# A change to a kernel

A Trainium2 kernel in raw Bass. Each change is traced through the code before it is run; then its result is given, and at the end why.

## The inputs

From the reference program:

~~~python
kernel_name = 'mk_audio_tower_d1_tok_audfeat512_r4_466a31'
~~~

The reference program's inputs, by name, type and shape:

~~~text
x: float32 [8, 750, 128]
L0_tok_W1: float32 [128, 512]
L0_tok_b1: float32 [512]
L0_tok_W2: float32 [512, 512]
L0_tok_b2: float32 [512]
L0_tok_W3: float32 [512, 1]
L0_tok_b3: float32 [1]
L0_attn_norm_w: float32 [1, 1, 128]
L0_attn_w_qkv: float32 [128, 1536]
L0_attn_mem_kv: float32 [2, 8, 64, 8]
L0_attn_w_out: float32 [512, 128]
L0_attn_b_out: float32 [128]
L0_attn_out_norm_w: float32 [1, 1, 128]
L0_ffn_switch_w: float32 [16, 128]
L0_ffn_switch_b: float32 [16]
L0_ffn_expert_w: float32 [16, 128, 128]
L0_ffn_expert_b: float32 [16, 128]
~~~

## The kernel

This version passes the check below. Parts that the changes do not touch are left out, as marked.

~~~python
from contextlib import ExitStack
import numpy as np
import concourse.bass as bass
from concourse import mybir
F32 = mybir.dt.float32
F32R = mybir.dt.float32r
BF16 = mybir.dt.bfloat16
U32 = mybir.dt.uint32
I32 = mybir.dt.int32
ALU = mybir.AluOpType
ACT = mybir.ActivationFunctionType
AX = mybir.AxisListType
class Counted:
    def __init__(self, sem, per):
        self.sem, self.per = sem, per
    def count(self, b, k):
        return b * self.per + k
def after(eng, counted, b, k):
    eng.wait_ge(counted.sem, counted.count(b, k))
def audio_tower(nc, x, x_t, W1, b1, W2, b2, W3, b3, norm_w, w_qkv, mem_kv, w_out, b_out, out_norm_w,
                switch_t, switch_b, expert_t, expert_b, mem_v, out):
    B, T, C = x.shape
    H = W1.shape[1]
    G = T // 2
    GJ = G // TP
    HK = H // 128
    HALF = T // 2
    HP = HALF + 1
    HEADS, D = mem_kv.shape[1], mem_kv.shape[2]
    NM = mem_kv.shape[3]
    HID = HEADS * D
# ... lines 32 to 34 left out
    TOKS = [slice(a, min(a + 128, G)) for a in range(0, G, 128)]
    KJ = len(KEYS)
    MEM = G - TOKS[-1].start
    E = switch_t.shape[1]
    CAP = int(1.2 * B * G / E)
    SLOT_ROWS = B - 2
    N = SLOT_ROWS * G
    TS = 120
    ROOM = 2 * TS
    SLOTS = E * ROOM
    EPS = 1e-5
    ROOT_C = float(C) ** 0.5
    LAST = B - 1
    PRIOR = B - 2
# ... lines 49 to 51 left out
    with ExitStack() as ctx:
        def sb(name, shape, dt=F32):
            return ctx.enter_context(nc.sbuf_tensor(name, shape, dt))
        def counted(name, per):
# ... lines 56 to 62 stand in the diff
        psC = [ctx.enter_context(nc.psum_tensor(f"psC{i}", [128, 512], F32)) for i in range(4)]
        ident = sb("ident", [128, 128])
# ... lines 65 to 68 left out
        tri_b = sb("tri_b", [TP, TP], BF16)
        neg_g = sb("neg_g", [TP, G])
# ... lines 71 to 77 stand in the diff
        b1c = sb("b1c", [128, HK])
        b2_all = sb("b2r", [128, H])
        b2r = b2_all[0:TP]
# ... lines 81 to 86 stand in the diff
        wo = sb("wo", [128, HEADS // 2, C])
        bor = sb("bor", [TP, C])
# ... lines 89 to 103 left out
        xTh = sb("xTh", [C, 2, HP], F32R); xTl = sb("xTl", [C, 2, HP], F32R)
        h1 = sb("h1", [128, HK, 2, HP])
        h1h = sb("h1h", [128, HK, 2, HP], F32R); h1l = sb("h1l", [128, HK, 2, HP], F32R)
        h2b = sb("h2b", [TP, 4, H])
        z = sb("z", [TP, TJ])
        sg = sb("sg", [TP, 3, TJ])
# ... lines 110 to 125 left out
        Wqf = qa[:].rearrange("p j d -> p (j d)")
# ... lines 127 to 149 left out
        rm = sb("rm", [TP, GJ])
# ... lines 151 to 153 left out
        rp = sb("rp", [TP, GJ])
        cnt = sb("cnt", [TP, GJ + 1, E], BF16)
# ... lines 156 to 162 stand in the diff
        base = basef[0:TP]
        W2f = basef[:].rearrange("p j c -> p (j c)")[:, 0:HK * H].rearrange("p (k n) -> p k n", k=HK)
        ck = sb("ck", [TP, B * GJ])
        idx_g = sb("idx_g", [TP, B * GJ], U32)
        sx_a = ewf[0:TS]
        sx_b = h2b[0:TS].rearrange("p k n -> p (k n)").rearrange("p (e c) -> p e c", e=E)
        ya = h1[0:TS].rearrange("p k i t -> p (k i t)")[:, 0:E * C].rearrange("p (e c) -> p e c", e=E)
# ... lines 170 to 181 left out
        last_only = [t[:, i * G:(i + 1) * G] for t in wide for i in range(t.shape[1] // G)][0:E]
        ring = [t[:].rearrange("p j c -> p (j c)")[:, i * G:(i + 1) * G] for t in (xt_all, xs_all, dx_all) for i in range(2)] + [b2_all[:, 0:G], W3_all[:, 0:G]]
# ... lines 184 to 190 stand in the diff
        s_csel = sem("s_csel")
        s_ones = sem("s_ones")
        s_prep = sem("s_prep")
# ... lines 194 to 196 left out
        c_x = counted("c_x", 32); c_xs = counted("c_xs", 16)
        c_xt = [counted(f"c_xt{i}", 16) for i in range(2)]; c_xth = counted("c_xth", 2); c_xtl = counted("c_xtl", 2)
        c_dx = counted("c_dx", 1)
        c_l1 = counted("c_l1", 8); c_g1 = counted("c_g1", 8); c_h1h = counted("c_h1h", 2); c_h1l = counted("c_h1l", 2)
        c_l2 = counted("c_l2", 6); c_b2 = counted("c_b2", 6); c_g2 = counted("c_g2", 6); c_z = counted("c_z", 6)
# ... lines 202 to 212 left out
        c_qt = counted("c_qt", 3); c_qtc = counted("c_qtc", 3)
        c_ctx = counted("c_ctx", 1); c_cbd = counted("c_cbd", 1)
        c_m = counted("c_m", 1); c_rk = counted("c_rk", 1); c_ms = counted("c_ms", 1)
        c_fin = counted("c_fin", 1); c_o = counted("c_o", 1); c_ss = counted("c_ss", 3); c_rs2 = counted("c_rs2", 1); c_rt2 = counted("c_rt2", 1); c_rt3 = counted("c_rt3", 1); c_ro = counted("c_ro", 1)
        c_on = counted("c_on", 1); c_h2 = counted("c_h2", 1)
        c_bn2 = counted("c_bn2", 3); c_mv2 = counted("c_mv2", 1); c_var2 = counted("c_var2", 1); c_rs3 = counted("c_rs3", 1); c_xf = counted("c_xf", 1)
        c_xft = counted("c_xft", 1); c_xfc = counted("c_xfc", 1); c_lg = counted("c_lg", 1); c_lb = counted("c_lb", 1)
# ... lines 220 to 226 stand in the diff
        s_ext = sem("s_ext"); s_exc = sem("s_exc"); s_ey = sem("s_ey"); s_ya = sem("s_ya"); s_yb = sem("s_yb"); s_yd = sem("s_yd")
        s_yst = sem("s_yst"); s_yg = [sem(f"s_yg{b}") for b in range(SLOT_ROWS)]
        s_res = sem("s_res"); s_out = sem("s_out"); s_tail = sem("s_tail")
        s_rmw = {b: sem(f"s_rmw{b}") for b in (PRIOR, LAST)}; s_rmt = {b: sem(f"s_rmt{b}") for b in (PRIOR, LAST)}
# ... lines 231 to 236 stand in the diff
            if row_is(b, PRIOR):
                return psA[1][:, G + 1:]
            return psC[3] if row_is(b, LAST) else psA[0]
        def bank_pos(b):
            return psA[1][:, G + 1 + GJ * E:] if ends(b) else psC[1]
# ... lines 242 to 247 left out
        def row_is(b, row):
            return isinstance(b, int) and b == row
        def ends(b):
            return row_is(b, LAST - 1) or row_is(b, LAST)
# ... lines 252 to 255 left out
        def bank_vq(b, j):
            return psC[1] if row_is(b, LAST) and j == 2 else psC[(2 + j) % 4]
        def bank_v(b, j):
            return psC[(0, 2, 3)[j]] if row_is(b, LAST) else bank_vq(b, j)
        def bank_k(b, p):
            return psC[(0, 2, 3, 1)[p]] if row_is(b, LAST) else psC[(1 + p) % 4]
# ... lines 262 to 268 stand in the diff
        def bank_fold(half):
            return psC[1] if half == 0 else psC[3]
# ... lines 271 to 274 left out
        def half_cols(j):
            c = (j % GJ) * TP
            return j // GJ, slice(c, c + TP)
# ... lines 278 to 295 left out
        def _(sp):
            def load_tokens(b, prev):
                if prev is not None:
                    after(sp, c_dx, prev, 1)
                for p in (slice(0, WIDE), slice(WIDE, TP)):
                    sp.dma_start(xt[p], x[bass.ds(b, 1)].rearrange("o (p j) c -> p (o j) c", j=TJ)[p]).then_inc(c_x.sem, 16)
            def load_next_tokens(b, prev):
                if prev is not None:
                    after(sp, c_dx, prev, 1)
                sp.dma_start(xs[0:TP - 1, 0, :],
                             x[bass.ds(b, 1)].rearrange("o (p j) c -> p (o j) c", j=TJ)[1:TP, 0, :]).then_inc(c_xs.sem, 16)
            def load_turned(b, prev):
                if prev is not None:
                    after(sp, c_xtl, prev, 2)
# ... lines 310 to 320 stand in the diff
            for dst, src in ((b3r[:], b3.partition_broadcast(TP)),
                             (nwc[:], norm_w.rearrange("a b c -> c (a b)")), (Wqf, w_qkv),
# ... lines 323 to 328 left out
                sp.dma_start(dst, src, allow_slow_non_contiguous=True).then_inc(s_wr, 16)
# ... lines 330 to 332 left out
            sp.wait_ge(s_zero, 5)
            sp.dma_start(v[MEM:MEM + NM, KJ - 1, :], mem_v).then_inc(s_mem, 16)
            sp.dma_start(ewT[:], expert_t).then_inc(s_ew, 16)
            sp.dma_start(ewf[0:64].rearrange("p e c -> p (e c)"),
                         expert_b.rearrange("e c -> (e c)").partition_broadcast(64)).then_inc(s_eb, 16)
            for i in range(2):
                rows = SLOTS // 2
                sp.dma_start(slot_x[i * rows:(i + 1) * rows].rearrange("(p r) c -> p r c", p=TS), zero).then_inc(s_zfill, 16)
# ... lines 341 to 347 left out
            sp.wait_ge(s_ebl, 2)
            for i in range(2):
                of = slice(8 * i, 8 * i + 8)
                part = slot_x[0:SLOTS].rearrange("(s e) c -> s e c", e=E)[:, of]
                sp.dma_start(sx_a[:, of, :], part[0:TS]).then_inc(s_sx[i], 16)
                sp.dma_start(sx_b[:, of, :], part[TS:ROOM]).then_inc(s_sx[i], 16)
            for i in range(4):
# ... lines 355 to 358 left out
                sp.dma_start(part[0:TS], ya[:, of, :]).then_inc(s_yst, 16)
                sp.dma_start(part[TS:ROOM], yb[:, of, :]).then_inc(s_yst, 16)
            for n, b in enumerate(ROW_ORDER):
                sp.wait_ge(s_res, n + 1)
                sp.dma_start(out[b].rearrange("(j p) c -> p j c", p=TP)[0:WIDE], yg[b][0:WIDE]).then_inc(s_out, 16)
            sp.wait_ge(s_out, 16 * B)
            sp.wait_ge(s_tail, 16 * B)
        @block.gpsimd
        def _(pool):
# ... lines 368 to 370 left out
            pool.affine_select(out=ident[:], in_=ident[:], compare_op=ALU.not_equal, fill=1.0, base=0,
                               pattern=[[-1, 128]], channel_multiplier=1).then_inc(s_ident, 1)
            pool.memset(xTh[:, :, HALF:HP].bitcast(F32), 0.0).then_inc(s_const, 1)
            pool.memset(xTl[:, :, HALF:HP].bitcast(F32), 0.0).then_inc(s_const, 1)
# ... lines 375 to 382 left out
            pool.affine_select(out=tri[:], in_=ones[0:TP, 0:TP], compare_op=ALU.is_ge, fill=0.0, base=-1,
                               pattern=[[1, TP]], channel_multiplier=-1).then_inc(s_const, 1)
            pool.affine_select(out=tri_b[:], in_=ones_b[:], compare_op=ALU.is_ge, fill=0.0, base=0,
                               pattern=[[1, TP]], channel_multiplier=-1).then_inc(s_const, 1)
            pool.iota(neg_g[:], pattern=[[-1, G]], base=0, channel_multiplier=0,
# ... lines 388 to 395 stand in the diff
            pool.memset(euler[:], float(np.e)).then_inc(s_const, 1)
            pool.memset(sx[:], 0.0).then_inc(s_const, 1)
            pool.memset(parts[:], 1.0 / G).then_inc(s_const, 1)
            pool.memset(cnt[:], 0.0).then_inc(s_const, 1)
            pool.memset(xh[:, 0:1].bitcast(F32), 0.0).then_inc(s_const, 1)
            pool.memset(xl[:, 0:1].bitcast(F32), 0.0).then_inc(s_const, 1)
            pool.wait_ge(s_const, N_CONST)
            def differences(b, prev):
                after(pool, c_x, b, 32)
                after(pool, c_xs, b, 16)
                if prev is not None:
                    after(pool, c_warp, prev, 1)
                pool.tensor_tensor(dx[:, 0:TJ - 1, :], xt[:, 0:TJ - 1, :], xt[:, 1:TJ, :], ALU.subtract)
                pool.tensor_tensor(dx[:, TJ - 1, :], xt[:, TJ - 1, :], xs[:, 0, :], ALU.subtract).then_inc(c_dx.sem, 1)
            def sigmoid_pow(b, prev):
                after(pool, c_nz, b, 1)
                if prev is not None:
                    after(pool, c_s, prev, 1)
                pool.tensor_tensor(sg[:, 1], euler[:], sg[:, 0], ALU.pow).then_inc(c_sig.sem, 1)
# ... lines 415 to 429 left out
            def counts(b, prev):
# ... lines 431 to 435 left out
                for j in range(GJ):
                    after(pool, c_cnt, b, j + 1)
# ... lines 438 to 468 stand in the diff
                if r is not None:
                    scatter(r, before(r))
                if m is not None:
                    differences(m, before(m))
                if f is not None:
                    norm1(f, before(f))
                if k is not None:
                    norm2(k, before(k))
# ... lines 477 to 483 stand in the diff
                                            in_offset=bass.IndirectOffsetOnAxis(ap=idx_g[:, b * GJ + j:b * GJ + j + 1], axis=0),
                                            bounds_check=SLOTS - 1, oob_is_err=True).then_inc(s_yg[b], 16)
            def opening():
                differences(0, None)
                pool.wait_ge(s_const, N_CONST)
                sigmoid_pow(0, None)
                differences(1, 0)
                norm1(0, None)
            def ending():
                sigmoid_pow(PRIOR, PRIOR - 1)
                scatter(PRIOR - 2, PRIOR - 3)
                norm1(PRIOR, PRIOR - 1)
# ... lines 496 to 504 stand in the diff
                counts(PRIOR, PRIOR - 1)
                fetch(0, 0, GJ)
# ... lines 507 to 514 left out
        def _(act):
            def copy(out_, in_):
                return nc.scalar.activation(out_, in_, ACT.Copy)
            def x_hi(b, prev, i):
                after(act, c_xt[i], b, 16)
                if prev is not None:
                    after(act, c_l1, prev, 8)
                copy(xTh[:, i, 0:HALF], xTf[:, i, :]).then_inc(c_xth.sem, 1)
            def gelu1(b, prev, i, k):
                n = i * HK + k
# ... lines 525 to 536 stand in the diff
                nc.scalar.activation(slot, slot, ACT.Gelu).then_inc(c_g2.sem, 1)
            def take_h(b, prev):
                after(act, c_warp, b, 1)
                if prev is not None:
                    after(act, c_xn, prev, 1)
                    after(act, c_hres, prev, 1)
                copy(h[:].rearrange("p j c -> p (j c)"), bank_warp(b)[0:TP, 0:GJ * C]).then_inc(c_h.sem, 1)
            def xn_hi(b, prev):
# ... lines 545 to 547 left out
                copy(xh[:, 1:], bank_xn(b)[:, 0:G]).then_inc(c_xh.sem, 1)
            def take_v(b, prev, j):
# ... lines 550 to 553 left out
                copy(v[0:n, j, :], bank_v(b, j)[0:n, :]).then_inc(c_vc.sem, 1)
            def query_exp(b, j):
                after(act, c_qs, b, j + 1)
                nc.scalar.activation(q[:, j, :], q[:, j, :], ACT.Exp).then_inc(c_qe.sem, 1)
            def memory_keys(b, p):
# ... lines 559 to 564 left out
                copy(bank_k(b, p)[:, 1 + G:1 + NK], mk[:, p, :]).then_inc(c_mk.sem, 1)
# ... lines 566 to 582 left out
                nc.scalar.activation(rs3[:, 1], rs3[:, 0], ACT.Sqrt).then_inc(c_rt3.sem, 1)
            def route_exp(b, prev):
# ... lines 585 to 590 stand in the diff
                    after(act, c_ctx, prev, 1)
                n = KEYS[j].stop - KEYS[j].start
                copy(kT[0:n, j, :], psC[j][0:n, :]).then_inc(c_kta.sem, 1)
            def take_qt(b, prev, n):
# ... lines 595 to 598 left out
                copy(qT[:, j, :, :].rearrange("p a t -> p (a t)"), psC[j][:, 0:PAIRS * TP]).then_inc(c_qtc.sem, 1)
            def take_ctx(b, prev):
# ... lines 601 to 603 left out
                copy(cbd[:].rearrange("p i d -> p (i d)"), psC[0][:, 0:HEADS // 2 * D]).then_inc(c_cbd.sem, 1)
            def take_xft(b, prev):
# ... lines 606 to 608 left out
                copy(xf_turned(b), bank_xf(b)[:, 0:G]).then_inc(c_xfc.sem, 1)
# ... lines 610 to 616 left out
            def upper_biases():
                act.wait_ge(s_eb, 16)
                act.wait_ge(s_zfill, 32)
                copy(eb_parts[0:64], ewf[0:64].rearrange("p e c -> p (e c)")).then_inc(s_ebh, 1)
            def take_tokens(p):
# ... lines 622 to 626 left out
                copy(sxT[:, p % 2, :], psA[0][:, 0:2 * ROOM]).then_inc(s_exc, 1)
            def take_outputs(p):
# ... lines 629 to 632 left out
                pair = slice(2 * p, 2 * p + 2)
                ps = psB[p % 2][0:TS, :].rearrange("p (e c) -> p e c", c=C)
                copy(ya[:, pair, :], ps[:, 0:2, :]).then_inc(s_ya, 1)
                copy(yb[:, pair, :], ps[:, 2:4, :]).then_inc(s_yb, 1)
# ... lines 637 to 702 left out
                if m is not None:
                    gelu2(m, 4)
# ... lines 705 to 713 stand in the diff
                x_hi_next(0)
                gelu1(0, None, 1, 3)
                gelu1(1, 0, 0, 0)
                h1_upper(0, None, 1)
# ... lines 718 to 755 left out
            def ending():
# ... lines 757 to 793 left out
                query_exp(PRIOR, 2)
                key_exp(PRIOR, PRIOR - 1, 2)
# ... lines 796 to 810 stand in the diff
                xn_hi(LAST, PRIOR)
                take_tokens(2)
# ... lines 813 to 853 left out
            act.dma_start(W1f[:], W1).then_inc(s_w1, 16)
            act.dma_start(b1c[:], b1.rearrange("(k p) -> p k", p=128), allow_slow_non_contiguous=True).then_inc(s_b1, 16)
# ... lines 856 to 859 left out
            act.wait_ge(s_b1, 16)
            pipeline(opening, step, ending)
        @block.tensor
        def _(pe):
            mm = nc.tensor.matmul
            def split(ps, wh, wl, mh, ml):
                mm(ps, wh, ml, start=True, stop=False)
                mm(ps, wl, mh, start=False, stop=False)
# ... lines 868 to 877 stand in the diff
                        after(pe, c_g1, prev, 7 + n)
# ... lines 879 to 890 stand in the diff
                    after(pe, c_b2, prev, TJ - 1 + j)
                ps = psB[j % 2][0:TP, :]
                for k in range(HK):
                    hi, lo = h1h[:, k, i, cols], h1l[:, k, i, cols]
                    mm(ps, lo, W2h[:, k, :], start=k == 0, stop=False)
                    mm(ps, hi, W2l[:, k, :], start=False, stop=False)
                    last = mm(ps, hi, W2h[:, k, :], start=False, stop=k == HK - 1)
                last.then_inc(c_l2.sem, 1)
            def sums(b, prev):
                after(pe, c_s, b, 2)
                after(pe, c_scan, b, 1)
                if prev is not None:
                    after(pe, c_ke, prev, PAIRS)
                for col, w in enumerate((tri, parts)):
                    last = mm(psC[3][0:TP, col:col + 1], w[:], pre[:, TJ - 1:TJ], start=True, stop=True)
                last.then_inc(c_cs.sem, 1)
            def warp(b, prev):
                after(pe, c_clip, b, 1)
                after(pe, c_dx, b, 1)
                if row_is(b, LAST):
                    after(pe, c_g1, b, 7)
                    after(pe, c_lb, b - 2, 1)
                elif prev is not None:
                    after(pe, c_qtc, prev, 3)
                for g in range(GJ):
                    for j in range(TJ):
                        last = mm(bank_warp(b)[0:TP, g * C:(g + 1) * C], A[:, j, g * TP:(g + 1) * TP], dx[:, j, :],
                                  start=j == 0, stop=j == TJ - 1)
                last.then_inc(c_warp.sem, 1)
# ... lines 920 to 929 left out
            def values(b, prev, j):
                after(pe, c_xl, b, 1)
                if prev is None:
                    pe.wait_ge(s_prep, N_PREP)
# ... lines 934 to 941 left out
                cols, w = TOKS[j], slice(2 * HID, 3 * HID)
                ps = bank_v(b, j)[0:cols.stop - cols.start, :]
                cols = slice(1 + cols.start, 1 + cols.stop)
                split(ps, xh[:, cols], xl[:, cols], Wqh[:, w], Wql[:, w]).then_inc(c_v.sem, 1)
            def queries(b, prev, j):
# ... lines 947 to 955 left out
                ps = bank_vq(b, j)[0:TP, :]
                cols, w = slice(1 + j * TP, 1 + (j + 1) * TP), slice(0, HID)
                split(ps, xh[:, cols], xl[:, cols], Wqh[:, w], Wql[:, w]).then_inc(c_q.sem, 1)
# ... lines 959 to 1038 left out
            def positions(b, f):
# ... lines 1040 to 1045 left out
                ps = bank_pos(b)[0:TP, 0:GJ * E]
# ... lines 1047 to 1065 left out
            def expert_products(p):
# ... lines 1067 to 1074 left out
                ps, xT = psB[p % 2], sxT[:, p % 2, :]
                bias = eb_parts[:, 2 * p * C:2 * (p + 1) * C].unsqueeze(1).to_broadcast([128, 2, 2 * C])
# ... lines 1077 to 1183 left out
            def opening():
# ... lines 1185 to 1187 left out
                layer1(0, None, 0, 3)
                layer1(0, None, 1, 0)
# ... lines 1190 to 1198 stand in the diff
                setup()
                layer1(1, 0, 0, 3)
                layer2(0, None, 3)
                layer2(0, None, 4)
                layer2(0, None, 5)
# ... lines 1204 to 1226 left out
            def ending():
# ... lines 1228 to 1258 left out
                layer2(LAST, PRIOR, 3)
# ... lines 1260 to 1262 left out
                keys(PRIOR, PRIOR - 1, 2)
                layer2(LAST, PRIOR, 4)
# ... lines 1265 to 1279 stand in the diff
                expert_tokens(1)
                xn_transposed(LAST, PRIOR)
# ... lines 1282 to 1360 left out
            pe.wait_ge(s_const, 2)
            pipeline(opening, step, ending)
        @block.vector
        def _(dve):
            vec = nc.vector
            def setup():
# ... lines 1367 to 1375 stand in the diff
            def x_lo(b, prev, i):
                after(dve, c_xth, b, i + 1)
                if prev is not None:
                    after(dve, c_l1, prev, 8)
                vec.tensor_tensor(xTl[:, i, 0:HALF], xTf[:, i, :], xTh[:, i, 0:HALF], ALU.subtract).then_inc(c_xtl.sem, 1)
            def h1_lower(b, prev, i):
                if prev is not None:
                    after(dve, c_l2, prev, GJ * (i + 1))
                after(dve, c_h1h, b, i + 1)
                vec.tensor_tensor(h1l[:, :, i, :], h1[:, :, i, :], h1h[:, :, i, :], ALU.subtract).then_inc(c_h1l.sem, 1)
            def bias2(b, prev, j):
                if prev is None and j == 0:
                    dve.wait_ge(s_w3, 32)
# ... lines 1389 to 1393 left out
                vec.tensor_tensor(h2b[:, h2_slot(j), :], psB[j % 2][0:TP, :], b2r, ALU.add).then_inc(c_b2.sem, 1)
            def dot3(b, prev, j):
# ... lines 1396 to 1398 left out
                vec.tensor_tensor_reduce(h2b[:, h2_slot(j), :], h2b[:, h2_slot(j), :], W3r, 1.0, 0.0, ALU.mult, ALU.add,
                                         z[:, j:j + 1]).then_inc(c_z.sem, 1)
            def minus_z(b, prev):
                after(dve, c_z, b, TJ)
                if prev is not None:
                    after(dve, c_sig, prev, 1)
                vec.tensor_scalar(sg[:, 0], z[:], b3r[:, 0:1], -1.0, ALU.add, ALU.mult).then_inc(c_nz.sem, 1)
            def scan(b, prev):
                after(dve, c_sig, b, 1)
                if prev is not None:
                    after(dve, c_s, prev, 2)
                vec.tensor_scalar(sg[:, 2], sg[:, 1], 1.0, None, ALU.add).then_inc(c_s.sem, 1)
                after(dve, c_s, b, 1)
                if prev is not None:
                    after(dve, c_cs, prev, 1)
                vec.reciprocal(sx[:, 0:TJ], sg[:, 2]).then_inc(c_s.sem, 1)
                after(dve, c_s, b, 2)
                vec.tensor_tensor_scan(pre[:, 0:TJ], ones[0:TP, 0:TJ], sx[:, 0:TJ], 0.0, ALU.mult, ALU.add).then_inc(c_scan.sem, 1)
            def lengths(b, prev):
                after(dve, c_cs, b, 1)
                vec.reciprocal(rt[:], psC[3][0:TP, 1:2]).then_inc(c_rt.sem, 1)
# ... lines 1420 to 1422 left out
                vec.tensor_scalar(cs[:], pre[:, 0:TJ], psC[3][0:TP, 0:1], rt[:, 0:1], ALU.add, ALU.mult).then_inc(c_csn.sem, 1)
            def warp_weights(b, prev):
# ... lines 1425 to 1431 left out
                vec.tensor_scalar(A[:, :, 0:G - 1], A[:, :, 0:G - 1], 1.0, None, ALU.min).then_inc(c_clip.sem, 1)
# ... lines 1433 to 1437 left out
            def moments1(b, prev):
                after(dve, c_h, b, 1)
                for j in range(GJ):
                    vec.bn_stats(st[:, j, :], h[:, j, :]).then_inc(c_bn.sem, 1)
                after(dve, c_bn, b, 3)
                dve.wait_ge(s_const, N_CONST)
                for j in range(GJ):
                    last = vec.bn_aggr(mv1[:, j, :], st[:, j, :])
                last.then_inc(c_mv.sem, 1)
                after(dve, c_mv, b, 1)
                if prev is not None:
                    after(dve, c_rs1, prev, 1)
                vec.tensor_scalar(rs1[:, 0], mv1[:, :, 1], float(C), 1e-24 * EPS, ALU.mult, ALU.max).then_inc(c_var.sem, 1)
# ... lines 1451 to 1463 left out
            def query_max(b, prev, j):
                after(dve, c_q, b, j + 1)
                ps = bank_vq(b, j)[0:TP, :].rearrange("p (h d) -> p h d", h=HEADS)
# ... lines 1467 to 1504 left out
            def out_norm(b, prev):
# ... lines 1506 to 1508 left out
                vec.tensor_tensor(o[:], psC[0][0:TP, 0:GJ * C].rearrange("p (j c) -> p j c", j=GJ),
                                  bor[:].unsqueeze(1).to_broadcast([TP, GJ, C]), ALU.add).then_inc(c_o.sem, 1)
# ... lines 1511 to 1518 left out
                vec.tensor_tensor(o[:], o[:], onr[:].unsqueeze(1).to_broadcast([TP, GJ, C]), ALU.mult).then_inc(c_on.sem, 1)
# ... lines 1520 to 1528 left out
            def moments2(b, prev):
# ... lines 1530 to 1533 left out
                dve.wait_ge(s_const, N_CONST)
# ... lines 1535 to 1540 left out
                vec.tensor_scalar(rs3[:, 0], mv2[:, :, 1], EPS, None, ALU.add).then_inc(c_var2.sem, 1)
# ... lines 1542 to 1547 left out
            def own_counts(b, prev):
# ... lines 1549 to 1552 left out
                for j in range(GJ):
                    after(dve, c_cnt, b, j + 1)
                    vec.tensor_tensor(cnt[:, j + 1, :], cnt[:, j, :], oh[:, j, :], ALU.add).then_inc(c_cnt.sem, 1)
# ... lines 1556 to 1566 left out
            def take_logits(b, prev):
# ... lines 1568 to 1570 left out
                vec.tensor_tensor(lg[:], bank_lg(b)[0:TP, 0:GJ * E].rearrange("p (j e) -> p j e", j=GJ),
                                  swbr[:].unsqueeze(1).to_broadcast([TP, GJ, E]), ALU.add).then_inc(c_lb.sem, 1)
            def route(b, prev):
# ... lines 1574 to 1580 left out
                    after(dve, c_sume, prev, 1)
                vec.tensor_tensor(le[:], lg[:], mxb, ALU.subtract).then_inc(c_ls.sem, 1)
# ... lines 1583 to 1590 stand in the diff
                    after(dve, c_cnt, prev, 4)
                    after(dve, c_pos, prev, 1)
                vec.tensor_tensor(oh[:], rkb, rm[:].unsqueeze(2).to_broadcast([TP, GJ, E]), ALU.is_equal).then_inc(c_oh.sem, 1)
            def place_in_expert(b, prev):
# ... lines 1595 to 1607 stand in the diff
                after(dve, c_le, b, 1)
                vec.tensor_reduce(sume[:], le[:], AX.X, ALU.add).then_inc(c_sume.sem, 1)
                after(dve, c_sume, b, 1)
                vec.reciprocal(rp[:], sume[:]).then_inc(c_rp.sem, 1)
            def keep_base(b, prev):
# ... lines 1613 to 1615 left out
                vec.tensor_tensor(ckb, keep[:], rp[:], ALU.mult).then_inc(c_ck.sem, 1)
                after(dve, c_ck, b, 1)
                vec.tensor_tensor(nk[:], rp[:], ckb, ALU.subtract).then_inc(c_ck.sem, 1)
                after(dve, c_ck, b, 2)
                for j in range(GJ):
                    vec.scalar_tensor_tensor(base[:, bass.ds(b * GJ + j, 1), :].rearrange("p o c -> p (o c)"), xf[:, j, :], nk[:, j:j + 1], h2[:, j, :],
                                             ALU.mult, ALU.add).then_inc(c_base.sem, 1)
# ... lines 1623 to 1626 left out
            def spread_choice(b):
                after(dve, c_rm, b, 1)
                after(dve, c_h2, b, 1)
                vec.tensor_copy(rmw[:], rm[:].unsqueeze(2).to_broadcast([TP, GJ, C])).then_inc(s_rmw[b], 1)
            def lower_biases():
                vec.tensor_scalar(part32[:], ones[:, 0:TS], 1.0 / 32, None, ALU.mult).then_inc(s_ebl, 1)
                dve.wait_ge(s_ebh, 1)
                vec.tensor_tensor(eb_parts[32:64], ewf[32:64].rearrange("p e c -> p (e c)"), eb_parts[32:64], ALU.subtract).then_inc(s_ebl, 1)
            def take_outputs(p):
                dve.wait_ge(s_ey, p + 1)
                ps = psB[p % 2][0:TS, :].rearrange("p (e c) -> p e c", c=C)
                vec.tensor_copy(ya[:, 2 * p:2 * p + 2, :], ps[:, 0:2, :]).then_inc(s_yd, 1)
                vec.tensor_copy(yb[:, 2 * p:2 * p + 2, :], ps[:, 2:4, :]).then_inc(s_yd, 1)
            def own_experts(b):
# ... lines 1641 to 1651 left out
                vec.tensor_scalar(ohT[b], bank_chosen(b)[0:TP, 0:G], rank_e[:, 0:1], None, ALU.is_equal).then_inc(s_only[b], 1)
                after(dve, c_xfc, b, 1)
            def own_tokens(b, e):
                if b == PRIOR and e >= RING:
                    dve.wait_ge(s_dense[b], e - RING + 1)
                vec.scalar_tensor_tensor(only[b][e], bank_chosen(b)[:, 0:G], float(E - e), xf_turned(b), ALU.is_equal, ALU.mult).then_inc(s_only[b], 1)
# ... lines 1658 to 1670 left out
            def step(m, f, k, r):
# ... lines 1672 to 1744 left out
                    place_in_expert(k, before(k))
                if m is not None:
# ... lines 1747 to 1753 stand in the diff
                h1_lower(0, None, 1)
                setup()
# ... lines 1756 to 1793 left out
            def ending():
# ... lines 1795 to 1834 left out
                bias2(LAST, PRIOR, 4)
                query_sum(PRIOR, PRIOR - 1)
# ... lines 1837 to 1852 stand in the diff
                keep_base(PRIOR - 1, PRIOR - 2)
                residual(PRIOR, PRIOR - 1)
# ... lines 1855 to 1931 left out
            dve.wait_ge(s_w1, 16)
            vec.tensor_copy(W1h[:], W1f[:]).then_inc(s_prep, 1)
            dve.wait_ge(s_prep, 1)
            x_lo(0, None, 0)
# ... lines 1936 to 1951 stand in the diff
def laid_out(inputs):
    x, expert_w, mem_v = inputs["x"], inputs["L0_ffn_expert_w"], inputs["L0_attn_mem_kv"][1]
    rows, tokens, channels = x.shape
    turned = x.reshape(rows, tokens // TJ, TJ, channels).transpose(0, 3, 2, 1).reshape(rows, channels, tokens)
# ... lines 1956 to 1973 left out
~~~

## The check

Each version is built for the chip and then run in the instruction-level simulator with its race detector on. The run must end, and the outputs must be finite and agree with the reference within bounds. A version can fail by a data race, a semaphore race, a deadlock, NaN or inf, wrong values, a read of memory that it has not written, or a refusal by the build. The simulator fills memory that was never written with NaN and refuses most reads of bytes that still belong to an earlier tile.

## Change 1, to the kernel above

~~~diff
--- before.py
+++ after.py
@@ -56,7 +56,7 @@
             return Counted(ctx.enter_context(nc.semaphore(name)), per)
         def sem(name):
             return ctx.enter_context(nc.semaphore(name))
-        slot_x = nc.dram_tensor("slot_x", [SLOTS + N, C], F32, kind="Internal").ap()
+        slot_x = nc.dram_tensor("slot_x", [N * E, C], F32, kind="Internal").ap()
         slot_y = nc.dram_tensor("slot_y", [SLOTS, C], F32, kind="Internal").ap()
         psA = [ctx.enter_context(nc.psum_tensor(f"psA{i}", [128, 512], F32)) for i in range(2)]
         psB = [ctx.enter_context(nc.psum_tensor(f"psB{i}", [128, 512], F32)) for i in range(2)]
@@ -71,7 +71,6 @@
         m_half = sb("m_half", [TP, GJ])
         euler = sb("euler", [TP, TJ])
         rank = sb("rank", [TP, E])
-        tok = sb("tok", [TP, GJ])
         rank_e = sb("rank_e", [TP, 1])
         W1f = sb("W1f", [C, H]); W1h = sb("W1h", [C, H], F32R); W1l = sb("W1l", [C, H], F32R)
         W2h = sb("W2h", [128, HK, H], F32R); W2l = sb("W2l", [128, HK, H], F32R)
@@ -81,6 +80,7 @@
         W3_all = sb("W3r", [128, H])
         W3r = W3_all[0:TP]
         b3r = sb("b3r", [TP, 1])
+        b3n = sb("b3n", [TP, 1])
         nwc = sb("nwc", [C, 1])
         Wqh = sb("Wqh", [C, 3 * HID], F32R); Wql = sb("Wql", [C, 3 * HID], F32R)
         mk = sb("mk", [128, PAIRS, NM])
@@ -156,7 +156,6 @@
         pp = sb("pp", [TP, GJ, E])
         pos = sb("pos", [TP, GJ])
         keep = sb("keep", [TP, GJ])
-        place = sb("place", [TP, 5, GJ])
         idx_s = sb("idx_s", [TP, GJ], U32)
         nk = sb("nk", [TP, GJ])
         basef = sb("basef", [128, B * GJ, C])
@@ -184,7 +183,8 @@
         only = {PRIOR: [ring[e % RING] for e in range(E)], LAST: last_only}
         rmw = osq
         ohT = {PRIOR: neg_g[:], LAST: kT[0:TP, 0, 0:G]}
-        s_w1 = sem("s_w1"); s_b1 = sem("s_b1"); s_w2 = sem("s_w2"); s_w3 = sem("s_w3")
+        s_w2h = sem("s_w2h"); s_w2l = sem("s_w2l"); s_h1h = sem("s_h1h"); s_h1l = sem("s_h1l")
+        s_w1 = sem("s_w1"); s_b1 = sem("s_b1"); s_w2 = [sem(f"s_w2{k}") for k in range(HK)]; s_w3 = sem("s_w3")
         s_wr = sem("s_wr")
         s_ident = sem("s_ident")
         s_const = sem("s_const")
@@ -220,7 +220,7 @@
         c_mx = counted("c_mx", 1); c_eq = counted("c_eq", 2); c_rm = counted("c_rm", 1); c_oh = counted("c_oh", 1)
         c_ls = counted("c_ls", 1); c_le = counted("c_le", 1); c_sume = counted("c_sume", 1); c_rp = counted("c_rp", 1)
         c_cnt = counted("c_cnt", 4); c_pos = counted("c_pos", 1); c_pp = counted("c_pp", 2)
-        c_keep = counted("c_keep", 1); c_idx = counted("c_idx", 9); c_sct = counted("c_sct", 48)
+        c_keep = counted("c_keep", 1); c_idx = counted("c_idx", 2); c_sct = counted("c_sct", 48)
         c_ck = counted("c_ck", 2); c_base = counted("c_base", 3)
         s_sx = [sem(f"s_sx{i}") for i in range(2)]
         s_ebh = sem("s_ebh"); s_ebl = sem("s_ebl")
@@ -231,6 +231,8 @@
         s_only = {b: sem(f"s_only{b}") for b in (PRIOR, LAST)}; s_dense = {b: sem(f"s_dense{b}") for b in (PRIOR, LAST)}
         ROW_ORDER = [PRIOR, 0, 1, 2, LAST, 3, 4, 5]
         block = ctx.enter_context(nc.Block())
+        def bank_l1(b, n):
+            return psC[n - 2] if row_is(b, 0) and 2 <= n < 6 else psA[n % 2]
         def bank_xf(b):
             return psC[2] if row_is(b, LAST) else psA[1]
         def bank_lg(b):
@@ -262,7 +264,7 @@
         WIDE = TP // 16 * 16
         HALVES = (0, 1)
         FILLERS = 14
-        WARM_UP = 14
+        WARM_UP = 12
         def head(half, i):
             h = half * HEADS // 2 + i
             return slice(h * D, (h + 1) * D)
@@ -310,11 +312,13 @@
                 for i in range(2):
                     sp.dma_start(xTf[:, i, :], x_t[bass.ds(b, 1), :, i * HALF:(i + 1) * HALF].rearrange("o c t -> c (o t)")).then_inc(c_xt[i].sem, 16)
             load_turned(0, None)
-            sp.dma_start(W2f, W2.rearrange("(k p) n -> p k n", p=128)).then_inc(s_w2, 16)
+            for k in range(HK):
+                sp.dma_start(W2f[:, k, :], W2[k * 128:(k + 1) * 128]).then_inc(s_w2[k], 16)
             for dst, src in ((b2r, b2.partition_broadcast(TP)), (W3r, W3.rearrange("h o -> (o h)").partition_broadcast(TP))):
                 sp.dma_start(dst, src).then_inc(s_w3, 16)
             load_turned(1, 0)
-            sp.wait_ge(s_w2, 16)
+            for k in range(HK):
+                sp.wait_ge(s_w2[k], 16)
             load_tokens(0, None)
             sp.wait_ge(s_zero, 2)
             load_next_tokens(0, None)
@@ -388,8 +392,6 @@
                       allow_small_or_imprecise_dtypes=True).then_inc(s_const, 1)
             pool.iota(rank[:], pattern=[[-1, E]], base=E, channel_multiplier=0,
                       allow_small_or_imprecise_dtypes=True).then_inc(s_const, 1)
-            pool.iota(tok[:], pattern=[[TP, GJ]], base=SLOTS, channel_multiplier=1,
-                      allow_small_or_imprecise_dtypes=True).then_inc(s_const, 1)
             pool.iota(rank_e[:], pattern=[[0, 1]], base=E, channel_multiplier=-1,
                       allow_small_or_imprecise_dtypes=True).then_inc(s_const, 1)
             pool.memset(m_half[:], -0.5).then_inc(s_const, 1)
@@ -438,31 +440,11 @@
                     pool.tensor_tensor(cnt[:, j + 1, :], cnt[:, j, :], oh[:, j, :], ALU.add).then_inc(c_cnt.sem, 1)
             def scatter(b, prev):
                 pool.wait_ge(s_zfill, 32)
-                after(pool, c_pp, b, 2)
-                after(pool, c_rm, b, 1)
-                if prev is not None:
-                    after(pool, c_sct, prev, 48)
-                    after(pool, c_idx, prev, 9)
-                after(pool, c_keep, b, 1)
-                pool.tensor_scalar(place[:, 0], pos[:], float(E), None, ALU.mult).then_inc(c_idx.sem, 1)
                 after(pool, c_idx, b, 1)
-                pool.tensor_tensor(place[:, 1], place[:, 0], rm[:], ALU.subtract).then_inc(c_idx.sem, 1)
-                after(pool, c_idx, b, 2)
-                pool.tensor_tensor(place[:, 2], place[:, 1], tok[:], ALU.subtract).then_inc(c_idx.sem, 1)
-                after(pool, c_idx, b, 3)
-                pool.tensor_tensor(place[:, 3], place[:, 2], keep[:], ALU.mult).then_inc(c_idx.sem, 1)
-                after(pool, c_idx, b, 4)
-                pool.tensor_tensor(place[:, 4], place[:, 3], tok[:], ALU.add).then_inc(c_idx.sem, 1)
-                after(pool, c_idx, b, 5)
-                pool.tensor_copy(idx_s[:], place[:, 4]).then_inc(c_idx.sem, 1)
-                pool.tensor_scalar(place[:, 2], place[:, 4], float(SLOTS - 1), None, ALU.min).then_inc(c_idx.sem, 1)
-                pool.tensor_scalar(tok[:], tok[:], float(G), None, ALU.add).then_inc(c_idx.sem, 1)
-                after(pool, c_idx, b, 8)
-                pool.tensor_copy(idx_g[:, bass.ds(b * GJ, GJ)], place[:, 2]).then_inc(c_idx.sem, 1)
                 for j in range(GJ):
                     pool.indirect_dma_start(out=slot_x, out_offset=bass.IndirectOffsetOnAxis(ap=idx_s[:, j:j + 1], axis=0),
                                             in_=xf[:, j, :], in_offset=None,
-                                            bounds_check=SLOTS + N - 1, oob_is_err=True).then_inc(c_sct.sem, 16)
+                                            bounds_check=N * E - 1, oob_is_err=True).then_inc(c_sct.sem, 16)
             def step(m, f, k, r):
                 if f is not None:
                     sigmoid_pow(f, before(f))
@@ -477,7 +459,7 @@
                     norm3(k, before(k))
                     counts(k, before(k))
             def fetch(b, first, end):
-                after(pool, c_idx, SLOT_ROWS - 1, 9)
+                after(pool, c_idx, SLOT_ROWS - 1, 2)
                 pool.wait_ge(s_yst, 128)
                 for j in range(first, end):
                     pool.indirect_dma_start(out=yg[b][:, j, :], out_offset=None, in_=slot_y,
@@ -496,9 +478,8 @@
                 norm2(PRIOR - 1, PRIOR - 2)
                 norm3(PRIOR - 1, PRIOR - 2)
                 counts(PRIOR - 1, PRIOR - 2)
+                differences(LAST, PRIOR)
                 scatter(PRIOR - 1, PRIOR - 2)
-                sigmoid_pow(LAST, PRIOR)
-                differences(LAST, PRIOR)
                 norm1(LAST, PRIOR)
                 norm2(PRIOR, PRIOR - 1)
                 norm3(PRIOR, PRIOR - 1)
@@ -525,12 +506,16 @@
                 after(act, c_l1, b, n + 1)
                 if prev is not None and k == 0:
                     after(act, c_h1l, prev, i + 1)
-                nc.scalar.activation(h1[:, k, i, :], psA[n % 2][:, 0:HP], ACT.Gelu, bias=b1c[:, k:k + 1]).then_inc(c_g1.sem, 1)
+                nc.scalar.activation(h1[:, k, i, :], bank_l1(b, n)[:, 0:HP], ACT.Gelu, bias=b1c[:, k:k + 1]).then_inc(c_g1.sem, 1)
             def h1_upper(b, prev, i):
                 after(act, c_g1, b, HK * (i + 1))
                 if prev is not None:
                     after(act, c_l2, prev, GJ * (i + 1))
                 copy(h1h[:, :, i, :], h1[:, :, i, :]).then_inc(c_h1h.sem, 1)
+            def h1_upper_first(pair):
+                after(act, c_g1, 0, 2 * pair + 2)
+                ks = slice(2 * pair, 2 * pair + 2)
+                copy(h1h[:, ks, 0, :], h1[:, ks, 0, :]).then_inc(s_h1h if pair == 0 else c_h1h.sem, 1)
             def gelu2(b, j):
                 after(act, c_b2, b, j + 1)
                 slot = h2b[:, h2_slot(j), :]
@@ -585,6 +570,11 @@
                 after(act, c_ls, b, 1)
                 nc.scalar.activation(le[:].rearrange("p j e -> p (j e)"), le[:].rearrange("p j e -> p (j e)"),
                                      ACT.Exp).then_inc(c_le.sem, 1)
+            def own_sigmoid(b, prev):
+                act.wait_ge(s_prep, N_PREP)
+                after(act, c_s, prev, 2)
+                after(act, c_z, b, TJ)
+                nc.scalar.activation(sg[:, 1], z[:], ACT.Exp, bias=b3n[:, 0:1], scale=-1.0).then_inc(c_sig.sem, 1)
             def take_kt(b, prev, j):
                 after(act, c_kt, b, j + 1)
                 if prev is not None:
@@ -705,9 +695,10 @@
             def opening():
                 gelu1(0, None, 0, 0)
                 gelu1(0, None, 0, 1)
+                h1_upper_first(0)
                 gelu1(0, None, 0, 2)
                 gelu1(0, None, 0, 3)
-                h1_upper(0, None, 0)
+                h1_upper_first(1)
                 gelu1(0, None, 1, 0)
                 gelu1(0, None, 1, 1)
                 gelu1(0, None, 1, 2)
@@ -796,15 +787,16 @@
                 gelu2(LAST, 4)
                 memory_keys(PRIOR, 3)
                 gelu2(LAST, 5)
+                own_sigmoid(LAST, PRIOR)
                 key_exp(PRIOR, PRIOR - 1, 3)
                 take_kt(PRIOR, PRIOR - 1, 0)
                 take_kt(PRIOR, PRIOR - 1, 1)
                 take_kt(PRIOR, PRIOR - 1, 2)
                 take_qt(PRIOR, PRIOR - 1, 0)
                 take_ctx(PRIOR, PRIOR - 1)
+                take_h(LAST, PRIOR)
                 take_qt(PRIOR, PRIOR - 1, 1)
                 take_qt(PRIOR, PRIOR - 1, 2)
-                take_h(LAST, PRIOR)
                 take_tokens(0)
                 take_tokens(1)
                 memory_keys(LAST, 0)
@@ -868,10 +860,11 @@
                 return mm(ps, wh, mh, start=False, stop=True)
             def layer1(b, prev, i, k):
                 n = i * HK + k
-                if prev is None and i == 0 and k % 2 == 0:
-                    pe.wait_ge(s_prep, 2 + k // 2)
                 after(pe, c_xtl, b, i + 1)
-                if n >= 2:
+                if prev is None:
+                    if n >= 6:
+                        after(pe, c_g1, b, n - 5)
+                elif n >= 2:
                     after(pe, c_g1, b, n - 1)
                 else:
                     if prev is not None:
@@ -879,12 +872,33 @@
                     if b >= 3:
                         after(pe, c_lb if n == 0 else c_xfc, b - 3, 1)
                 w = slice(k * 128, (k + 1) * 128)
-                split(psA[n % 2][:, 0:HP], W1h[:, w], W1l[:, w], xTh[:, i, :], xTl[:, i, :]).then_inc(c_l1.sem, 1)
+                ps = bank_l1(b, n)[:, 0:HP]
+                if prev is None and i == 0 and k % 2 == 0:
+                    pe.wait_ge(s_prep, 1)
+                    mm(ps, W1h[:, w], xTl[:, i, :], start=True, stop=False)
+                    mm(ps, W1h[:, w], xTh[:, i, :], start=False, stop=False)
+                    pe.wait_ge(s_prep, 2 + k // 2)
+                    mm(ps, W1l[:, w], xTh[:, i, :], start=False, stop=True).then_inc(c_l1.sem, 1)
+                else:
+                    split(ps, W1h[:, w], W1l[:, w], xTh[:, i, :], xTl[:, i, :]).then_inc(c_l1.sem, 1)
+            def layer2_first(j, ks):
+                _, cols = half_cols(j)
+                for k in ks:
+                    pe.wait_ge(s_w2l, k + 1)
+                    if k < 2:
+                        pe.wait_ge(s_h1l, 1)
+                    else:
+                        after(pe, c_h1l, 0, 1)
+                    hi, lo = h1h[:, k, 0, cols], h1l[:, k, 0, cols]
+                    ps = psB[j][0:TP, :]
+                    mm(ps, lo, W2h[:, k, :], start=k == 0, stop=False)
+                    mm(ps, hi, W2l[:, k, :], start=False, stop=False)
+                    last = mm(ps, hi, W2h[:, k, :], start=False, stop=k == HK - 1)
+                if HK - 1 in ks:
+                    last.then_inc(c_l2.sem, 1)
             def layer2(b, prev, j):
                 i, cols = half_cols(j)
                 after(pe, c_h1l, b, i + 1)
-                if prev is None and j == 0:
-                    pe.wait_ge(s_prep, 5)
                 if j >= 2:
                     after(pe, c_b2, b, j - 1)
                 elif prev is not None:
@@ -1190,9 +1204,11 @@
                 layer1(0, None, 1, 1)
                 layer1(0, None, 1, 2)
                 layer1(0, None, 1, 3)
-                layer2(0, None, 0)
+                layer2_first(0, (0, 1))
+                layer2_first(1, (0, 1))
+                layer2_first(0, (2, 3))
+                layer2_first(1, (2, 3))
                 layer1(1, 0, 0, 0)
-                layer2(0, None, 1)
                 layer1(1, 0, 0, 1)
                 layer1(1, 0, 0, 2)
                 layer2(0, None, 2)
@@ -1265,15 +1281,15 @@
                 layer2(LAST, PRIOR, 5)
                 keys(PRIOR, PRIOR - 1, 3)
                 keep_clock()
+                sums(LAST, PRIOR)
                 k_transposed(PRIOR, PRIOR - 1, 0)
                 k_transposed(PRIOR, PRIOR - 1, 1)
                 k_transposed(PRIOR, PRIOR - 1, 2)
-                sums(LAST, PRIOR)
                 q_transposed(PRIOR, PRIOR - 1, 0)
                 context(PRIOR, PRIOR - 1)
+                warp(LAST, PRIOR)
                 q_transposed(PRIOR, PRIOR - 1, 1)
                 q_transposed(PRIOR, PRIOR - 1, 2)
-                warp(LAST, PRIOR)
                 fold(PRIOR, PRIOR - 1, LAST)
                 expert_tokens(0)
                 attend(PRIOR, PRIOR - 1)
@@ -1367,9 +1383,10 @@
                 dve.wait_ge(s_wr, 16 * N_WR)
                 vec.tensor_scalar(Wqf, Wqf, nwc[:, 0:1], ROOT_C, ALU.mult, ALU.mult).then_inc(s_prep, 1)
                 vec.tensor_scalar(onr[:], onr[:], ROOT_C, None, ALU.mult).then_inc(s_prep, 1)
+                vec.tensor_scalar(b3n[:], b3r[:], -1.0, None, ALU.mult).then_inc(s_prep, 1)
+                dve.wait_ge(s_prep, 6)
+                vec.tensor_copy(Wqh[:], Wqf).then_inc(s_prep, 1)
                 dve.wait_ge(s_prep, 7)
-                vec.tensor_copy(Wqh[:], Wqf).then_inc(s_prep, 1)
-                dve.wait_ge(s_prep, 8)
                 vec.tensor_tensor(Wql[:], Wqf, Wqh[:], ALU.subtract).then_inc(s_prep, 1)
                 dve.wait_ge(s_const, N_CONST)
                 dve.wait_ge(s_prep, N_PREP)
@@ -1583,8 +1600,6 @@
                 after(dve, c_eq, b, 1)
                 vec.tensor_tensor(eq[:], eq[:], rkb, ALU.mult).then_inc(c_eq.sem, 1)
                 after(dve, c_eq, b, 2)
-                if prev is not None and prev < SLOT_ROWS:
-                    after(dve, c_idx, prev, 1)
                 vec.tensor_reduce(rm[:], eq[:], AX.X, ALU.max).then_inc(c_rm.sem, 1)
                 after(dve, c_rm, b, 1)
                 if prev is not None:
@@ -1595,13 +1610,15 @@
                 after(dve, c_pos, b, 1)
                 vec.tensor_tensor(pp[:], bank_pos(b)[0:TP, 0:GJ * E].rearrange("p (j e) -> p j e", j=GJ), oh[:], ALU.mult).then_inc(c_pp.sem, 1)
                 after(dve, c_pp, b, 1)
-                if prev is not None and prev < SLOT_ROWS:
-                    after(dve, c_idx, prev, 2)
                 vec.tensor_reduce(pos[:], pp[:], AX.X, ALU.add).then_inc(c_pp.sem, 1)
                 after(dve, c_pp, b, 2)
-                if prev is not None:
-                    if prev < SLOT_ROWS:
-                        after(dve, c_idx, prev, 4)
+                if not ends(b):
+                    if prev is not None:
+                        after(dve, c_sct, prev, 48)
+                    vec.scalar_tensor_tensor(idx_s[:], pos[:], float(E), rm[:], ALU.mult, ALU.subtract).then_inc(c_idx.sem, 1)
+                    after(dve, c_idx, b, 1)
+                    vec.tensor_scalar(idx_g[:, bass.ds(b * GJ, GJ)], idx_s[:], float(SLOTS - 1), None, ALU.min).then_inc(c_idx.sem, 1)
+                if prev is not None:
                     after(dve, c_ck, prev, 1)
                 vec.tensor_scalar(keep[:], pos[:], float(CAP), None, ALU.is_le).then_inc(c_keep.sem, 1)
             def probability(b, prev):
@@ -1747,7 +1764,6 @@
                     bias2(m, before(m), 4)
                     bias2(m, before(m), 5)
             def opening():
-                h1_lower(0, None, 0)
                 x_lo_next(0)
                 bias2(0, None, 0)
                 bias2(0, None, 1)
@@ -1837,16 +1853,15 @@
                 bias2(LAST, PRIOR, 5)
                 dot3(LAST, PRIOR, 4)
                 dot3(LAST, PRIOR, 5)
-                minus_z(LAST, PRIOR)
                 key_max(PRIOR, PRIOR - 1, 3)
+                scan(LAST, PRIOR)
                 query_norm(PRIOR, PRIOR - 1)
-                scan(LAST, PRIOR)
                 lengths(LAST, PRIOR)
                 warp_weights(LAST, PRIOR)
                 probability(PRIOR - 1, PRIOR - 2)
                 key_sum(PRIOR, PRIOR - 1)
+                moments1(LAST, PRIOR)
                 take_m(PRIOR, PRIOR - 1)
-                moments1(LAST, PRIOR)
                 normal1(LAST, PRIOR)
                 out_norm(PRIOR, PRIOR - 1)
                 xn_lo(LAST, PRIOR)
@@ -1936,16 +1951,24 @@
             for half in (slice(0, H // 2), slice(H // 2, H)):
                 vec.tensor_tensor(W1l[:, half], W1f[:, half], W1h[:, half], ALU.subtract).then_inc(s_prep, 1)
             x_lo(0, None, 1)
-            dve.wait_ge(s_w2, 16)
-            vec.tensor_copy(W2h[:], W2f).then_inc(s_prep, 1)
-            dve.wait_ge(s_prep, 4)
-            vec.tensor_tensor(W2l[:], W2f, W2h[:], ALU.subtract).then_inc(s_prep, 1)
+            for pair in range(2):
+                for k in (2 * pair, 2 * pair + 1):
+                    dve.wait_ge(s_w2[k], 16)
+                    vec.tensor_copy(W2h[:, k, :], W2f[:, k, :]).then_inc(s_w2h, 1)
+                    dve.wait_ge(s_w2h, k + 1)
+                    vec.tensor_tensor(W2l[:, k, :], W2f[:, k, :], W2h[:, k, :], ALU.subtract).then_inc(s_w2l, 1)
+                ks = slice(2 * pair, 2 * pair + 2)
+                if pair == 0:
+                    dve.wait_ge(s_h1h, 1)
+                else:
+                    after(dve, c_h1h, 0, 1)
+                vec.tensor_tensor(h1l[:, ks, 0, :], h1[:, ks, 0, :], h1h[:, ks, 0, :], ALU.subtract).then_inc(s_h1l if pair == 0 else c_h1l.sem, 1)
             pipeline(opening, step, ending)
 TP = 125
 TJ = 6
-N_CONST = 15
+N_CONST = 14
 N_WR = 11
-N_PREP = 9
+N_PREP = 8
 _INS = ['x', 'x_t', 'L0_tok_W1', 'L0_tok_b1', 'L0_tok_W2', 'L0_tok_b2', 'L0_tok_W3', 'L0_tok_b3', 'L0_attn_norm_w',
         'L0_attn_w_qkv', 'L0_attn_mem_kv', 'L0_attn_w_out', 'L0_attn_b_out', 'L0_attn_out_norm_w',
         'switch_t', 'L0_ffn_switch_b', 'expert_t', 'L0_ffn_expert_b', 'mem_v']
~~~

### Trace

1. The hunks, in diff order.
   - `slot_x` grows to `[N * E, C]`.
   - `tok` and `place` go, and `b3n [TP,1]` is added.
   - `s_w2` becomes a list of four, with new `s_w2h`, `s_w2l`, `s_h1h`, `s_h1l`.
   - `c_idx` goes from 9 to 2 per row.
   - `bank_l1` puts row 0's layer1 n=2..5 in psC[0..3]. WARM_UP drops to 12.
   - W2 arrives in four DMAs.
   - Pool loses the tok iota and the index arithmetic; the scatter bound and the fetch wait change.
   - Pool's ending drops `sigmoid_pow(LAST)` and puts `differences(LAST)` before `scatter(PRIOR - 1)`.
   - ACT gains `h1_upper_first` and `own_sigmoid`, and `take_h(LAST)` moves up.
   - PE splits row 0's layer1 waits, gains `layer2_first`, and moves `sums(LAST)` and `warp(LAST)` up.
   - DVE setup, `route`, `place_in_expert`, the ending and the prologue change. N_CONST becomes 14, N_PREP 8.

2. Sizes. TP=125 and TJ=6 give T=750, G=375, GJ=3. The row list has eight rows, so B=8, PRIOR=6, LAST=7, SLOT_ROWS=6, N=2250. The two halves of 8 experts give E=16. CAP=225, ROOM=240, SLOTS=3840, N*E=36000.

3. Can a scatter index leave `slot_x`? `idx_s = pos*E - rm`, where `rank` has base E and step -1, so rm is 1..16. A chosen token's pos is 1..2250 over the slot rows. The smallest index is 16-16=0 and the largest 36000-1=35999, equal to `N * E - 1`. The (pos, expert) pair makes each index unique, so the duplicate-index hazard in the Trainium skill's "DMA: Bandwidth & Descriptors" does not arise. Rows at or above 3840 are never loaded by the two `part` loads, which use `slot_x[0:SLOTS]`.

4. Overflow tokens. A pos of 226..240 now lands in real slots 3600..3839, which were formerly left zero. Expert outputs there are finite, and keep is 0 because `pos <= 225` is false. A pos above 240 makes `idx_g` 3839, a row `s_yst` 128 covers. The products with keep=0 vanish. Values agree with the old scheme.

5. Ordering of `idx_s`. DVE waits `c_sct` prev 48 before writing, so the earlier indirect DMAs have landed. For b=0 prev is None. The copy to `idx_g` waits `c_idx` 2b+1, as does pool's scatter. For b=5 that is 11, and fetch waits count(5,2)=12. Only DVE increments `c_idx`. `not ends(b)` leaves out rows 6 and 7, which have no scatter. Pool no longer reads pos, rm or keep, so the removed DVE waits protect nothing remaining. rm's own reader on DVE is closed by `after(dve, c_idx, b, 1)`.

6. Could the wait on `c_sct` hang? Row k's place needs scatter(k-1), which needs only `s_zfill` and c_idx(k-1,1). Earlier code made `route(k)` wait c_idx(k-1,1), produced inside the same scatter, so pool reached that point before DVE already. In the ending scatter(4) precedes the row 5 work on pool.

7. Constants. s_const loses one increment: 15 to 14. s_prep: W1h 1, W1l 2 and 3, Wqf 4, onr 5, b3n 6, Wqh 7 after waiting 6, Wql 8 after waiting 7. N_PREP=8 matches. b3r has landed by the `s_wr` wait before b3n.

8. Row 0 layer1. k=0 waits s_prep 1, runs two matmuls off W1h, then waits 2 for W1l's first half; k=2 waits 3 for the second. Start and stop flags are one per group. Banks: n=0,1 psA, n=2..5 psC[0..3], n=6 psA[0] after c_g1 1, n=7 psA[1] after c_g1 2. These are the gelus that read those banks. Row 1 n=0 waits c_g1(0,7), so all psC gelus (n=2..5) are done before the later `setup()`. `gelu1` reads through the same `bank_l1`.

9. Interleaved layer2. psB[0] gets k=0,1, psB[1] gets k=0,1, then each gets k=2,3. Two open groups in different banks do not clear each other's bits, as "PSUM — Partial Sum Buffer" of the Trainium skill ties the zero region to one bank. `start` is k==0, and c_l2 rises once per j, giving 1 and 2. layer2 j=2 waits c_b2 1.

10. h1 splits. ACT: gelu 0,1, then copy with `s_h1h` 1; gelu 2,3, then copy with c_h1h 1. DVE: W2 k=0,1, wait s_h1h 1, subtract with `s_h1l` 1; W2 k=2,3, wait c_h1h 1, subtract with c_h1l 1. The later upper and lower calls bring both to 2. PE waits `s_w2l` k+1 and the matching half. Is h1[:,0:2,0] safe from row 1's gelu, which waits only c_h1l(0,1)? The pair-0 subtract is earlier on DVE, a strict FIFO by the PSUM page, and DVE waited on `s_w2h` 3 and 4 between the two. Closed.

11. W2f aliases `basef`. Its last read is `W2l[:,3]`; the later `base` writes are on DVE, behind setup's `dve.wait_ge(s_prep, 6)`, which covers that read. Four DMAs each have their own semaphore, and SP waits on all four.

12. `own_sigmoid`: exp(-z + (-b3)) equals the old e^(-(z+b3)). It waits c_s(PRIOR,2), after the scan that read sg[:,1], and c_z(LAST,6). That wait also follows PRIOR's c_sig increment, so c_sig has one ordered source at a time. The dropped `minus_z(LAST)` fed only pool's dropped call.

13. Ending cycles.
    - PE `sums(LAST)` needs scan(LAST), from own_sigmoid and dot3(5), and c_ke(PRIOR,4). ACT does own_sigmoid, then key_exp 3; DVE does key_max 3, then scan. None needs k_transposed.
    - psC[3] is free of k_transposed, whose `take_kt` reads psC[0..2].
    - `warp(LAST)` needs warp_weights and `differences(LAST)`; neither needs q_transposed 1 or 2.
    - take_ctx precedes take_h on ACT, and context precedes warp on PE. moments1 before take_m needs only take_h; fold follows warp.
    - `differences(LAST)` needs c_warp(PRIOR), which norm1(PRIOR), earlier on pool, should already imply. `bank_warp` and norm1's body are left out.

14. Forecast. No fault was found. The riskiest new access is the DVE rewrite of `idx_s` while scatters read it, closed by `after(dve, c_sct, prev, 48)`; next is psC reuse after row 0, closed by c_g1(0,7). What remains is in unprinted lines around the reordered ending, so a pass is expected.

Verdict before the run: it passes the check (chance of passing: 83 in 100).

### Result

The version passed the check.

## Why change 1 passed

A near version failed with a semaphore race:

~~~text
SemaphoreRace: DVE (I-4218) waits for semaphore $106 s_w2 >= 16, which can be met by SP (I-54) (incremented it to 16) and also by SP (I-57) (incremented it to 64): on hardware the wait may pass after either.
~~~

From that version to this one:

~~~diff
--- before.py
+++ after.py
@@ -185,5 +185,5 @@
         ohT = {PRIOR: neg_g[:], LAST: kT[0:TP, 0, 0:G]}
         s_w2h = sem("s_w2h"); s_w2l = sem("s_w2l"); s_h1h = sem("s_h1h"); s_h1l = sem("s_h1l")
-        s_w1 = sem("s_w1"); s_b1 = sem("s_b1"); s_w2 = sem("s_w2"); s_w3 = sem("s_w3")
+        s_w1 = sem("s_w1"); s_b1 = sem("s_b1"); s_w2 = [sem(f"s_w2{k}") for k in range(HK)]; s_w3 = sem("s_w3")
         s_wr = sem("s_wr")
         s_ident = sem("s_ident")
@@ -314,9 +314,10 @@
             load_turned(0, None)
             for k in range(HK):
-                sp.dma_start(W2f[:, k, :], W2[k * 128:(k + 1) * 128]).then_inc(s_w2, 16)
+                sp.dma_start(W2f[:, k, :], W2[k * 128:(k + 1) * 128]).then_inc(s_w2[k], 16)
             for dst, src in ((b2r, b2.partition_broadcast(TP)), (W3r, W3.rearrange("h o -> (o h)").partition_broadcast(TP))):
                 sp.dma_start(dst, src).then_inc(s_w3, 16)
             load_turned(1, 0)
-            sp.wait_ge(s_w2, 16 * HK)
+            for k in range(HK):
+                sp.wait_ge(s_w2[k], 16)
             load_tokens(0, None)
             sp.wait_ge(s_zero, 2)
@@ -1953,5 +1954,5 @@
             for pair in range(2):
                 for k in (2 * pair, 2 * pair + 1):
-                    dve.wait_ge(s_w2, 16 * (k + 1))
+                    dve.wait_ge(s_w2[k], 16)
                     vec.tensor_copy(W2h[:, k, :], W2f[:, k, :]).then_inc(s_w2h, 1)
                     dve.wait_ge(s_w2h, k + 1)
~~~

The fragile place is the W2 load, now split so DVE can start on `W2f[:, 0, :]` while later parts are in flight. SP issues four DMAs with no wait between them. Each now does `.then_inc(s_w2[k], 16)`, and DVE does `dve.wait_ge(s_w2[k], 16)` before reading part k. Only that part's DMA can fill its semaphore, so 16 means that part has landed.

The near version put all four on one `s_w2`. The message says the wait for 16 can be met by SP I-54, which brought it to 16, and also by I-57, which brought it to 64. Those are likely the first and fourth loads, since 4 × 16 = 64.

The deciding rule comes from the Trainium skill's "DMA: Bandwidth & Descriptors" and agrees with the message. A DMA's 16 increments come from engines that finish independently, so DMAs in flight sharing a semaphore can pass a wait before the intended data has landed. The page reports stale reads from this on trn2; this kernel was not run on a chip.

The kernel before the change used one `s_w2` safely: a single DMA carried all of W2.

Elsewhere, `after(dve, c_sct, prev, 48)` guards the `idx_s` rewrite, with three scatters of 16 each waited in full. Row 1's `after(pe, c_g1, prev, 7 + n)` starts at 7, past the gelus that read psC.

The trace in hindsight. The forecast was right. Step 11 holds the deciding fact, "Four DMAs each have their own semaphore", but it does not say why one shared semaphore would race, and step 14 ranked the `idx_s` rewrite and psC reuse as riskiest instead. The recounts hold: indices 0 to 35999, `s_prep` reaching 8, layer1 waits of 1 and 2 for n=6 and n=7. Step 13 rested on left-out lines with "should already imply" for `differences(LAST)`, and on the unprinted `bank_warp`. The pass settles, for the simulator only, the doubts about the reordered ending.

To carry over. When one load is split into several DMAs so that a consumer can start on the first part, check that each partial wait is on a semaphore only that part's DMA increments, unless every increment the wait does not count is ordered after the wait or after the increments it counts; a running multiple of 16 on a semaphore shared by DMAs that nothing orders does not identify which part landed.
